# A change to a kernel

A Trainium2 kernel in raw Bass. Each change is traced through the code before it is run; then its result is given, and at the end why.

## The inputs

From the reference program:

~~~python
kernel_name = 'mk_prb_d2_jaxref_r8_5d6802'
~~~

The reference program's inputs, by name, type and shape:

~~~text
L0_attn_x: float32 [2, 512, 256]
L0_attn_rope_cache: float32 [512, 128]
L0_attn_position_ids: int32 [1, 512]
L0_attn_W_qkvz: float32 [256, 12288]
L0_attn_W_ba: float32 [256, 64]
L0_attn_conv_w: float32 [8192, 4]
L0_attn_dt_bias: float32 [32]
L0_attn_A_log: float32 [32]
L0_attn_norm_w: float32 [128]
L0_attn_W_out: float32 [4096, 256]
L0_ffn_w_gate_up: float32 [2048, 256]
L0_ffn_w_proj: float32 [256, 1024]
L1_attn_w_q: float32 [256, 256]
L1_attn_w_k: float32 [256, 64]
L1_attn_w_v: float32 [256, 64]
L1_attn_w_o: float32 [256, 256]
L1_attn_attn_norm_w: float32 [256]
L1_attn_moe_norm_w: float32 [256]
L1_attn_gate_w: float32 [256, 8]
L1_attn_w1: float32 [8, 256, 128]
L1_attn_w3: float32 [8, 256, 128]
L1_attn_w2: float32 [8, 128, 256]
L1_ffn_w1: float32 [1024, 256]
L1_ffn_b1: float32 [1024]
L1_ffn_w2: float32 [256, 1024]
L1_ffn_b2: float32 [256]
~~~

## The kernel

This version passes the check below. Parts that the changes do not touch are left out, as marked.

~~~python
from contextlib import ExitStack
import numpy as np
import concourse.bass as bass
from concourse import mybir
F32 = mybir.dt.float32
BF16 = mybir.dt.bfloat16
I32 = mybir.dt.int32
ALU = mybir.AluOpType
ACT = mybir.ActivationFunctionType
AX = mybir.AxisListType.X
P = 128
B, T, D = 2, 512, 256
KD = D // P
HK, VR, DH = 16, 2, 128
C = 64
NCH = T // C
BLK = (2 + VR) * DH
QKVZ = BLK + VR * DH
HC = VR * NCH
W = HK * VR * NCH
FF = 1024
LN_EPS, L2_EPS, RMS_EPS = 1e-5, 1e-6, 1e-6
NEG_EG, EG, KDEC, BETA, EL0, EL1 = range(6)
KINDS = 6
HEADS, KVH, HD = 16, 4, 16
REP = HEADS // KVH
SLOT = 32
TT = B * T // P
QT = T // P
EXPERTS = 8
Q_PARTS, K_PARTS = (0, 1, 0, 1, 2, 0), (0, 0, 1, 1, 0, 2)
SPLITS = len(Q_PARTS)
USED = SPLITS * HD
class Signal:
    def __init__(self, nc, name, per=1, unit=1):
        self.sem, self.per, self.unit = nc.alloc_semaphore(name, num=min(nc.free_semaphores)), per, unit
    def __call__(self, i=None, k=0):
        return self.sem, self.unit * (k * self.per + (self.per if i is None else i + 1))
def signals(nc, table):
    return {name: Signal(nc, name, abs(per), 1 if per > 0 else 16) for name, per in table.items()}
def stage_end(nc, made):
    ids = sorted(x.sem.num for x in made.values())
    assert ids == list(range(ids[0], ids[0] + len(ids)))
    nc.all_engine_barrier(sems_to_clear=range(ids[0], ids[-1] + 1))
    for x in made.values():
        nc.release_semaphore(x.sem)
class Chain:
    def __init__(self, engine, sig):
        self.engine, self.sig, self.n = engine, sig, 0
    def step(self, instruction):
        instruction.then_inc(self.sig.sem, 1)
        self.n += 1
        self.engine.wait_ge(self.sig.sem, self.n)
        return self.n - 1
def staged(nc, stage):
    return lambda n, shape, dt=F32: stage.enter_context(nc.sbuf_tensor(n, shape, dt))
def weave(*parts):
    live = {i: p for i, p in enumerate(parts) if p}
    at = dict.fromkeys(live, 0)
    while live:
        i = min(live, key=lambda x: live[x][2] + (at[x] + 0.5) / live[x][1] * (live[x][3] - live[x][2]))
        at[i] += 1
        if next(live[i][0], "end") == "end":
            assert at[i] == live[i][1], (live[i], at[i])
            del live[i]
def build(nc, known, a, out):
    bank, pair = psum(nc)
    sb = lambda n, shape, dt=F32: nc.alloc_sbuf_tensor(n, shape, dt)
    dram = lambda n, shape: nc.dram_tensor(n, shape, F32, kind="Internal").ap()
# ... lines 70 to 72 left out
    m["xT"] = sb("xT", [P, KD, NCH, P])
    m["tab"] = sb("tab", [P, HK, KINDS, VR, NCH])
    m["g"], m["gc"] = sb("g", [P, W]), sb("gc", [P, W])
    m["nw"], m["cwall"] = sb("nw", [P, 1]), sb("cwall", [P, (2 + VR) * HK, 4])
    m["stats"] = sb("bn", [P, NCH, 6]), sb("mv", [P, NCH, 2]), sb("rs", [P, 16])
    m["xT_d"] = dram("xT_d", [KD, P, B, T])
# ... lines 79 to 85 left out
    sb = staged(nc, outer)
# ... lines 87 to 108 left out
def psum(nc):
    pair = [nc.alloc_psum_tensor(f"banks{i}", [P, 2, 512], F32) for i in range(4)]
    return [pair[i // 2][:, i % 2, :] for i in range(8)], pair
def prep(nc, a, bank, sb, tmp, m):
# ... lines 113 to 116 left out
    con = lambda n, shape, dt=F32: nc.alloc_sbuf_tensor("c_" + n, shape, dt)
# ... lines 118 to 124 left out
    wba, xn = tmp("wba", [P, KD, 64]), tmp("xn", [P, NCH, D])
    dtb, alog = tmp("dtb", [P, HK * VR]), tmp("alog", [P, HK * VR])
    ta, tm, sp_ = (tmp(n, [P, W]) for n in ("ta", "tm", "sp"))
    four = lambda t: t[:, :].rearrange("p (k h n) -> p k h n", k=HK, h=VR)
    heads = lambda t: t[:, :].rearrange("p (k h) -> p k h", k=HK).unsqueeze(3).to_broadcast([P, HK, VR, NCH])
    ba = bank[2][:, :].rearrange("p (n k c) -> p k c n", n=NCH, k=HK)
    scratch = tab[:, :, :, :, :].rearrange("p k a h n -> p (k a h n)")
    part, col, *t = [scratch[:, i * P:(i + 1) * P].bitcast(I32) for i in range(8)]
    def on_sync(sp):
        for b in range(B):
            sp.dma_start(xa[b * C:(b + 1) * C, :, :], a["L0_attn_x"][b].rearrange("(n i) d -> i n d", i=C)).then_inc(s["px"].sem, 16)
        sp.wait_ge(*s["pxT"]())
        for b in range(B):
            for k in range(KD):
                sp.dma_start(m["xT_d"][k, :, b, :].rearrange("p (n i) -> p n i", i=C), xT[:, k, :, b * C:(b + 1) * C]).then_inc(s["pxTd"].sem, 16)
        sp.wait_ge(*s["pxTd"]())
    def on_gpsimd(pool):
        pool.iota(part[:, :], pattern=[[0, P]], base=0, channel_multiplier=1).then_inc(s["iota"].sem, 1)
        pool.iota(col[:, :], pattern=[[1, P]], base=0, channel_multiplier=0).then_inc(s["iota"].sem, 1)
        pool.wait_ge(*s["pln"](2))
        pool.wait_ge(s["const"].sem, n_const)
        pool.tensor_tensor(rs[:, 0:NCH], rs[:, 0:NCH], c["neghalf"][:, 0:NCH], ALU.pow).then_inc(s["prs"].sem, 1)
# ... lines 147 to 200 left out
        v.wait_ge(*s["pact"](3))
        gate.step(v.tensor_scalar(tab[:, :, NEG_EG, :, :], tab[:, :, EG, :, :], -1.0, None, ALU.mult))
        return ch.n
    def on_tensor(pe):
        pe.wait_ge(*s["pln"](3))
        pe.wait_ge(s["const"].sem, n_const)
        for n in range(NCH):
            if n >= 2:
                pe.wait_ge(*s["pxT"](n - 2))
            for k in range(KD):
                ins = pe.transpose(bank[n % 2][:, k * P:(k + 1) * P], xn[:, n, k * P:(k + 1) * P], c["ident"][:, :])
            ins.then_inc(s["pxTp"].sem, 1)
        pe.wait_ge(*s["pxT"]())
        pe.wait_ge(*s["pwba"]())
        for n in range(NCH):
            for k in range(KD):
                ins = pe.matmul(bank[2][:, n * 64:(n + 1) * 64], xT[:, k, n, :], wba[:, k, :], start=(k == 0), stop=(k == KD - 1))
        ins.then_inc(s["pba"].sem, 1)
        pe.wait_ge(*s["pgate"](5))
        pe.matmul(bank[2][:, 0:W], c["blktri"][:, :], g[:, :], start=True, stop=True)
        pe.matmul(bank[2][:, W:2 * W], c["same"][:, :], g[:, :], start=True, stop=True)
        for b in range(B):
            ins = pe.matmul(bank[3][:, b * W:(b + 1) * W], c["of"][b][:, :], g[:, :], start=True, stop=True)
        ins.then_inc(s["pgsum"].sem, 1)
    def on_scalar(act):
        act.dma_start(wba[:, :, :], a["L0_attn_W_ba"].rearrange("(k p) n -> p k n", p=P)).then_inc(s["pwba"].sem, 16)
        act.dma_start(m["cwall"][:, :, :], a["L0_attn_conv_w"].rearrange("(h p) j -> p h j", p=P)).then_inc(s["psmall"].sem, 16)
        act.dma_start(dtb[:, :], a["L0_attn_dt_bias"].partition_broadcast(P)).then_inc(s["psmall"].sem, 16)
        act.dma_start(alog[:, :], a["L0_attn_A_log"].partition_broadcast(P)).then_inc(s["psmall"].sem, 16)
        act.dma_start(m["nw"][:, :], a["L0_attn_norm_w"].rearrange("(p o) -> p o", o=1)).then_inc(s["psmall"].sem, 16)
        for n in range(NCH):
            act.wait_ge(*s["pxTp"](n))
            for k in range(KD):
                ins = act.copy(xT[:, k, n, :], bank[n % 2][:, k * P:(k + 1) * P])
            ins.then_inc(s["pxT"].sem, 1)
        act.wait_ge(*s["pba"]())
        act.activation(tab[:, :, BETA, :, :], ba[:, :, 0:VR, :], ACT.Sigmoid).then_inc(s["pact"].sem, 1)
        act.wait_ge(*s["pgate"](1))
        act.wait_ge(*s["psmall"]())
        act.activation(alog[:, :], alog[:, :], ACT.Exp)
        act.activation(tm[:, :], tm[:, :], ACT.Exp, scale=-1.0).then_inc(s["pact"].sem, 1)
        act.wait_ge(*s["pgate"](2))
        act.activation(sp_[:, :], tm[:, :], ACT.Ln).then_inc(s["pact"].sem, 1)
        act.wait_ge(*s["pgate"](7))
        act.activation(tab[:, :, KDEC, :, :], four(tm), ACT.Exp)
        act.activation(tab[:, :, EG, :, :], four(gc), ACT.Exp)
        for b, kind in ((0, EL0), (1, EL1)):
            ins = act.activation(tab[:, :, kind, :, :], bank[3][:, b * W:(b + 1) * W].rearrange("p (k h n) -> p k h n", k=HK, h=VR), ACT.Exp)
        ins.then_inc(s["pact"].sem, 1)
    n_const = on_vector(nc.vector)
    on_sync(nc.sync)
    on_gpsimd(nc.gpsimd)
    on_tensor(nc.tensor)
    on_scalar(nc.scalar)
    stage_end(nc, s)
    return c
PREP, REC, OUT = 40, 3 * NCH + 1, 4 + NCH
def gdn(nc, a, c, pair, bank, sb, dram, m):
    s = signals(nc, {
        "wqk": -2, "xsq": -2, "wv": -1, "xsv": -4, "wz": -1, "cm_out": -1, "blk": -8, "tu_out": -2, "base": -16, "wo": -1,
        "proj": 4, "Ep": 1, "Tp": 4, "KQ": 2, "zp": 4, "P2a_p": 2, "T16_p": 2, "U16_p": 2, "P2b_p": 1, "Ub_p": 1, "vT": 4,
        "KSp": 8, "TR": 8, "SUp": 8, "AV": 8, "oTp": 4, "wout": 4,
        "tap0": 4, "Y": 4, "Eexp": 1, "sqn": 4, "kT": 2, "z": 4, "P2a": 2, "UBlo": 1, "P2b": 1, "QSs": 8, "V2": 8, "V0": 8, "ssq": 8, "oT": 4,
        "gt": 1, "Esub": 1, "Emin": 1, "tap": 12, "norm": 5, "CM": 2, "sub": 31, "T16": 2, "U16": 2, "vn": 4, "UBhi": 1,
        "S0": 1, "R": 8, "S": 8, "o": 8, "ms": 1, "y": 4, "E": 1, "nrm": 1, "nEs": 1, "rq": 1, "zq": 1, "TU0": 2, "Sd": 8, "osz": 8, "rn": 1, "ogn": 2,
        "at0": 4, "tb0": 2})
    tab, g, gc, cw = m["tab"], m["g"], m["gc"], m["cwall"]
    xT, yacc = m["xT"], m["yacc"]
    two = lambda n, shape: [sb(f"{n}{i}", shape) for i in range(2)]
    wqk, wv = sb("wqk", [P, 2, KD, BLK]), sb("wv", [P, KD, BLK])
    wz, wo = sb("wz", [P, KD, VR * DH]), sb("wo", [P, VR, D])
    xs = sb("xs", [P, KD, 3, B, P])
    Yc = sb("Yc", [P, 2, B, T])
    Yqk, Yv = two("Yqk", [P, 2, NCH, B, C]), sb("Yv", [P, VR, NCH, B, C])
    kt, sq = two("kt", [P, NCH, DH]), sb("sq", [P, HC, C])
    nq, nk, nrm, rq, ink = (sb(n, [P, NCH]) for n in ("nq", "nk", "nrm", "rq", "ink"))
    skd, sk, nsk = two("skd", [P, VR, NCH]), sb("sk", [P, VR, NCH]), sb("nsk", [P, VR, NCH])
    vn, sz = two("vn", [P, NCH, VR, DH]), two("sz", [P, NCH, VR, DH])
    gt, E, CM = (sb(n, [P, VR, NCH, C]) for n in ("gt", "E", "CM"))
    AT, UB = two("AT", [P, VR, NCH, P]), two("UB", [P, HC, P])
    blk, tb, ub, tmp16 = (sb(n, [P, 16, 16]) for n in ("blk", "tb", "ub", "tmp16"))
    St, Sd = sb("St", [P, B, VR, DH]), sb("Sd", [P, B, VR, DH])
    R, QS, V0, V2 = (sb(n, [P, VR, DH]) for n in ("R", "QS", "V0", "V2"))
    og, ss, rn = two("og", [P, NCH, VR, DH]), two("ss", [P, HC]), two("rn", [P, HC])
    oT, junk = sb("oT", [P, VR, 2, P]), sb("junk", [P, VR, DH])
    cm_d, t_d, u_d = dram("cm_d", [P, HC, C]), dram("t_d", [P, 16, 16]), dram("u_d", [P, 16, 16])
    by_head = lambda t: t[:, :, :, :].rearrange("p h n i -> p (h n) i")
    Tn, U, P2, CMf = sq[:, :, :], by_head(E), by_head(gt), by_head(CM)
    P2b = gt[:, 0, :, :].rearrange("p n i -> p (n i)").rearrange("p (m i) -> p m i", i=32)
    Wq = a["L0_attn_W_qkvz"].rearrange("(k p) (h n) -> p k h n", p=P, n=QKVZ)
    Wo = a["L0_attn_W_out"].rearrange("(k h p) n -> p k h n", p=P, h=VR)
    of_head = lambda t, k: t[:, k * HC:(k + 1) * HC]
    six = lambda t: t.unsqueeze(2).to_broadcast([P, HC, C])
    rows_of = lambda mask, n=HC: c[mask][:, :].unsqueeze(1).to_broadcast([P, n, C])
    conv_w = lambda k, t: cw[:, (k, k + HK, k * VR + 2 * HK, k * VR + 2 * HK + 1)[t], :]
    pR, pV, pS = bank[5], bank[6], (bank[7][:, 0:256], bank[6][:, 256:512])
    chunks = lambda b_: b_.rearrange("p (m i) -> p m i", i=C)
    def sp_load_qk(sp, k):
        if k:
            sp.wait_ge(*s["proj"](1, k - 1))
        sp.dma_start(wqk[:, 0, :, :], Wq[:, :, k // 4, 0:BLK]).then_inc(s["wqk"].sem, 16)
        sp.dma_start(wqk[:, 1, :, :], Wq[:, :, k // 4 + 4, 0:BLK]).then_inc(s["wqk"].sem, 16)
        for b in range(B):
            sp.dma_start(xs[:, :, 0, b, :], m["xT_d"][:, :, b, (k % 4) * P:(k % 4 + 1) * P].rearrange("k p t -> p k t")).then_inc(s["xsq"].sem, 16)
    def sp_load_v(sp, k):
        if k:
            sp.wait_ge(*s["proj"](3, k - 1))
            sp.wait_ge(*s["zp"](3, k - 1))
        sp.dma_start(wv[:, :, :], Wq[:, :, k // 2 + 8, 0:BLK]).then_inc(s["wv"].sem, 16)
        for b in range(B):
            for v in range(VR):
                t0 = (k % 2) * 2 * P + v * P
                sp.dma_start(xs[:, :, 1 + v, b, :], m["xT_d"][:, :, b, t0:t0 + P].rearrange("k p t -> p k t")).then_inc(s["xsv"].sem, 16)
        sp.dma_start(wz[:, :, :], Wq[:, :, k, BLK:QKVZ]).then_inc(s["wz"].sem, 16)
    def sp_prepare(sp, k):
        for _ in range(6):
            yield
        if k + 1 < HK:
            sp_load_qk(sp, k + 1)
        for _ in range(12):
            yield
        sp.wait_ge(*s["CM"](1, k))
        sp.dma_start(cm_d, by_head(CM)).then_inc(s["cm_out"].sem, 16)
        sp.wait_ge(*s["cm_out"](0, k))
        if k:
            sp.wait_ge(*s["sub"](30, k - 1))
        for i in range(8):
            b, q = divmod(i, 4)
            r0 = b * C + q * 16
            sp.dma_start(blk[i * 16:(i + 1) * 16, :, :], cm_d[r0:r0 + 16, :, q * 16:(q + 1) * 16].rearrange("j m i -> m j i")).then_inc(s["blk"].sem, 16)
        for _ in range(7):
            yield
        sp.wait_ge(*s["sub"](30, k))
        sp.dma_start(t_d, tb[:, :, :]).then_inc(s["tu_out"].sem, 16)
        sp.dma_start(u_d, ub[:, :, :]).then_inc(s["tu_out"].sem, 16)
        sp.wait_ge(*s["tu_out"](1, k))
        sp.wait_ge(*s["TU0"](1, k))
        for i in range(8):
            b, q = divmod(i, 4)
            r0 = b * C + q * 16
            for dst, own in ((Tn, t_d), (U, u_d)):
                sp.dma_start(dst[r0:r0 + 16, :, q * 16:(q + 1) * 16], own[i * 16:(i + 1) * 16, :, :].rearrange("m i c -> i m c")).then_inc(s["base"].sem, 16)
        if k + 1 < HK:
            sp_load_v(sp, k + 1)
        for _ in range(14):
            yield
    def sp_finish(sp, k):
        if k:
            sp.wait_ge(*s["wout"](3, k - 1))
        sp.dma_start(wo[:, :, :], Wo[:, k, :, :]).then_inc(s["wo"].sem, 16)
        for _ in range(OUT - 1):
            yield
    def pe_project(pe, k, t):
        x_at, wt = (0, wqk[:, t, :, :]) if t < 2 else (t - 1, wv[:, :, :])
        pe.wait_ge(*(s["wqk"](1, k) if t < 2 else s["wv"](0, k)))
        pe.wait_ge(*(s["xsq"](1, k) if t < 2 else s["xsv"](3, k)))
        if t == 0 and k:
            pe.wait_ge(*s["vn"](3, k - 1))
        elif t == 1:
            pe.wait_ge(*s["Esub"](0, k))
        elif t == 2:
            pe.wait_ge(*s["sqn"](1, k))
        elif t == 3:
            pe.wait_ge(*s["CM"](1, k))
            pe.wait_ge(*s["sqn"](3, k))
        for b in range(B):
            for d in range(KD):
                ins = pe.matmul(pair[t % 2][:, b, :], xs[:, d, x_at, b, :], wt[:, d, :], start=(d == 0), stop=(d == KD - 1))
        ins.then_inc(s["proj"].sem, 1)
    def pe_z(pe, k, r):
        pe.wait_ge(*s["wz"](0, k))
        pe.wait_ge(*(s["z"](r - 1, k) if r else s["CM"](0, k)))
        for u in range(2):
            for d in range(KD):
                ins = pe.matmul(bank[4][:, u * 256:(u + 1) * 256], xT[:, d, 2 * r + u, :], wz[:, d, :], start=(d == 0), stop=(d == KD - 1))
        ins.then_inc(s["zp"].sem, 1)
    def pe_by_token(pe, k, t):
        pe.wait_ge(*s["Y"](t, k))
        pe.wait_ge(*s["tap"](3 * t + 2, k))
        for half in range(2):
            for u in range(4):
                ins = pe.transpose(bank[2 * t + half][:, u * P:(u + 1) * P], Yqk[k % 2][:, t, half * 4 + u, :, :].rearrange("p b i -> p (b i)"), c["ident"][:, :])
            ins.then_inc(s["Tp"].sem, 1)
    def pe_scores(pe, k, half):
        for u in range(4):
            n = half * 4 + u
            for b in range(B):
                ins = pe.matmul(bank[(4, 3)[half]][b * C:(b + 1) * C, u * P:(u + 1) * P], Yqk[k % 2][:, 1, n, b, :], Yqk[k % 2][:, 0:2, n, b, :], start=True, stop=True)
        ins.then_inc(s["KQ"].sem, 1)
    def pe_turn_v(pe, k, r):
        if r == 0:
            pe.wait_ge(*s["Y"](3, k))
            pe.wait_ge(*s["tap"](11, k))
        if r >= 2:
            pe.wait_ge(*s["vn"](r - 2, k))
        for u in range(2):
            for h in range(VR):
                ins = pe.transpose(bank[r % 2][:, (2 * u + h) * P:(2 * u + h + 1) * P], Yv[:, h, 2 * r + u, :, :].rearrange("p b i -> p (b i)"), c["ident"][:, :])
        ins.then_inc(s["vT"].sem, 1)
    def pe_pairs(pe, signal, lhs, rhs, r):
        for j in range(8):
            for b in range(B):
                bp = slice(b * C, (b + 1) * C)
                ins = pe.matmul(bank[2 + r][bp, j * C:(j + 1) * C], lhs[bp, r * 8 + j, :], rhs[bp, r * 8 + j, :], start=True, stop=True)
        ins.then_inc(s[signal].sem, 1)
    def pe_prepare(pe, k):
        pe_project(pe, k, 0)
        yield
        yield
        pe.wait_ge(*s["gt"](0, k))
        if k:
            pe.wait_ge(*s["UBhi"](0, k - 1))
        for h in range(VR):
            ins = pe.matmul(bank[2 + h], c["same"][:, :], gt[:, h, :, :], start=True, stop=True)
        ins.then_inc(s["Ep"].sem, 1)
        for _ in range(3):
            yield
        pe_project(pe, k, 1)
        yield
        pe_by_token(pe, k, 0)
# ... lines 421 to 470 left out
        yield
        pe_turn_v(pe, k, 3)
        yield
        pe.wait_ge(*s["U16"](1, k))
        for i in range(HC):
            for b in range(B):
                lo = b * C
                ins = pe.matmul(bank[2][lo + 32:lo + 64, i * 32:(i + 1) * 32], CMf[lo:lo + 32, i, 32:64], Tn[lo:lo + 32, i, 0:32], start=True, stop=True)
        ins.then_inc(s["P2b_p"].sem, 1)
        yield
        pe.wait_ge(*s["P2b"](0, k))
        for i in range(HC):
            for b in range(B):
                lo, hi = b * C, b * C + 32
                ins = pe.matmul(bank[3][lo:lo + 32, i * 32:(i + 1) * 32], P2b[hi:hi + 32, i, :], U[hi:hi + 32, i, 32:64], start=True, stop=True)
        ins.then_inc(s["Ub_p"].sem, 1)
        yield
    def pe_recur(pe, k):
        Y, U_, A_, K_ = Yqk[k % 2], UB[k % 2], AT[k % 2], kt[k % 2]
        pe.wait_ge(*s["UBhi"](0, k))
        pe.wait_ge(*s["UBlo"](0, k))
        pe.wait_ge(*s["S0"](0, k))
        for n in range(NCH):
            if n:
                pe.wait_ge(*s["S"](n - 1, k))
                pe.wait_ge(*s["o"](n - 1, k))
            elif k:
                pe.wait_ge(*s["o"](7, k - 1))
            for t, at in ((1, 0), (0, 256)):
                for b in range(B):
                    ins = pe.matmul(pR[b * C:(b + 1) * C, at:at + 256], Y[:, t, n, b, :], St[:, b, :, :], start=True, stop=True)
            ins.then_inc(s["KSp"].sem, 1)
            yield
            pe.wait_ge(*s["R"](n, k))
            if n or k:
                pe.wait_ge(*s["V0"](8 * k + n - 1))
            for h in range(VR):
                ins = pe.matmul(pV[:, h * DH:(h + 1) * DH], U_[:, h * NCH + n, :], R[:, h, :], start=True, stop=True)
            ins.then_inc(s["TR"].sem, 1)
            yield
            pe.wait_ge(*s["V0"](n, k))
            for b in range(B):
                bp = slice(b * C, (b + 1) * C)
                ins = pe.matmul(pS[b], K_[bp, n, :], V2[bp, :, :], start=True, stop=True)
            ins.then_inc(s["SUp"].sem, 1)
            pe.wait_ge(*s["QSs"](n, k))
            for h in range(VR):
                ins = pe.matmul(pR[:, h * DH:(h + 1) * DH], A_[:, h, n, :], V0[:, h, :], start=True, stop=True)
            ins.then_inc(s["AV"].sem, 1)
            yield
    def pe_finish(pe, k):
        yield
        yield
        yield
        pe.wait_ge(*s["wo"](0, k))
        pe.wait_ge(*s["z"](3, min(k + 2, HK - 1)))
        for r in range(NCH // 2):
            pe.wait_ge(*s["ogn"](r // 2, k))
            if r:
                pe.wait_ge(*s["y"](r - 1, k))
            elif k:
                pe.wait_ge(*s["y"](3, k - 1))
            for h in range(VR):
                for u in range(2):
                    ins = pe.transpose(bank[4][:, (2 * h + u) * P:(2 * h + u + 1) * P], og[k % 2][:, 2 * r + u, h, :], c["ident"][:, :])
            ins.then_inc(s["oTp"].sem, 1)
            yield
            pe.wait_ge(*s["oT"](r, k))
            for u in range(2):
                for h in range(VR):
                    ins = pe.matmul(bank[4][:, u * 256:(u + 1) * 256], oT[:, h, u, :], wo[:, h, :], start=(h == 0), stop=(h == VR - 1))
            ins.then_inc(s["wout"].sem, 1)
            yield
    def act_first_tap(act, k, t):
        act.wait_ge(*s["proj"](t, k))
        if t >= 2:
            act.wait_ge(*s["Y"](t - 2, k))
        act.activation(Yc[:, t % 2, :, :], pair[t % 2][:, :, :], ACT.Copy, scale=conv_w(k, t)[:, 3:4]).then_inc(s["tap0"].sem, 1)
    def act_silu(act, k, t):
        act.wait_ge(*s["tap"](3 * t + 2, k))
        if t == 0 and k >= 2:
            act.wait_ge(*s["KSp"](7, k - 2))
        if t == 2 and k:
            act.wait_ge(*s["vT"](3, k - 1))
        dst = Yqk[k % 2][:, t] if t < 2 else Yv[:, t - 2]
        for b in range(B):
            ins = act.activation(dst[:, :, b, :], Yc[:, t % 2, b, :].rearrange("p (n i) -> p n i", i=C), ACT.Silu)
        ins.then_inc(s["Y"].sem, 1)
    def act_squares(act, k, t, half):
        act.wait_ge(*s["Tp"](2 * t + half, k))
        if t == 0 and half == 0 and k:
            act.wait_ge(*s["rq"](0, k - 1))
            act.wait_ge(*s["P2b_p"](0, k - 1))
        elif t:
            act.wait_ge(*s["sqn"](half, k))
        for u in range(4):
            n = half * 4 + u
            ins = act.activation(sq[:, 2 * n:2 * n + 2, :].rearrange("p m i -> p (m i)"), bank[2 * t + half][:, u * P:(u + 1) * P], ACT.Square, accum_out=(nq, nk)[t][:, n:n + 1])
        ins.then_inc(s["sqn"].sem, 1)
    def act_z(act, k, r):
        act.wait_ge(*s["zp"](r, k))
        if r == 0 and k >= 2:
            act.wait_ge(*s["osz"](7, k - 2))
        act.activation(sz[k % 2][:, 2 * r:2 * r + 2, :, :], bank[4].rearrange("p (n h d) -> p n h d", n=2, h=VR), ACT.Silu).then_inc(s["z"].sem, 1)
    def act_prepare(act, k):
        yield
        act_first_tap(act, k, 0)
        for _ in range(4):
            yield
        act_silu(act, k, 0)
        yield
        act_first_tap(act, k, 1)
        act.wait_ge(*s["Emin"](0, k))
        act.activation(by_head(E), by_head(E), ACT.Exp).then_inc(s["Eexp"].sem, 1)
        yield
        act_squares(act, k, 0, 0)
        yield
        act_squares(act, k, 0, 1)
        yield
        yield
        act_silu(act, k, 1)
        yield
        yield
        act_squares(act, k, 1, 0)
        yield
        act_squares(act, k, 1, 1)
        yield
        if k >= 2:
            act.wait_ge(*s["SUp"](7, k - 2))
        for half in range(2):
            act.copy(kt[k % 2][:, half * 4:half * 4 + 4, :], bank[2 + half].rearrange("p (n d) -> p n d", d=DH)).then_inc(s["kT"].sem, 1)
        for _ in range(5):
            yield
        act_first_tap(act, k, 2)
        yield
        act_z(act, k, 0)
        yield
        act_first_tap(act, k, 3)
        yield
        yield
        act_z(act, k, 1)
# ... lines 612 to 641 left out
    def act_squared(act, k, n):
        act.wait_ge(*s["osz"](n, k))
        if n or k:
            act.wait_ge(*s["ssq"](8 * k + n - 1))
        for h in range(VR):
            ins = act.activation(junk[:, h, :], og[k % 2][:, n, h, :], ACT.Square, accum_out=ss[k % 2][:, n * VR + h:n * VR + h + 1])
        ins.then_inc(s["ssq"].sem, 1)
    def act_recur(act, k):
# ... lines 650 to 652 left out
        for n in range(NCH):
# ... lines 654 to 657 left out
            for h in range(VR):
                ins = act.activation(QS[:, h, :], pR[:, 256 + h * DH:256 + (h + 1) * DH], ACT.Copy, scale=tab[:, k, EG, h, n:n + 1])
            ins.then_inc(s["QSs"].sem, 1)
            act.wait_ge(*s["TR"](n, k))
            if n or k:
                act.wait_ge(*s["AV"](8 * k + n - 1))
            for h in range(VR):
                ins = act.activation(V2[:, h, :], pV[:, h * DH:(h + 1) * DH], ACT.Copy, scale=skd[k % 2][:, h, n:n + 1])
            ins.then_inc(s["V2"].sem, 1)
            act.copy(V0[:, :, :], pV[:, 0:256].rearrange("p (h d) -> p h d", h=VR)).then_inc(s["V0"].sem, 1)
# ... lines 668 to 672 left out
    def act_finish(act, k):
        yield
        yield
        yield
        for r in range(NCH // 2):
            act.wait_ge(*s["oTp"](r, k))
            if r or k:
                act.wait_ge(*s["wout"](4 * k + r - 1))
            act.activation(oT[:, :, :, :], bank[4].rearrange("p (h n t) -> p h n t", h=VR, n=2), ACT.Copy, scale=m["nw"][:, 0:1]).then_inc(s["oT"].sem, 1)
            yield
            yield
    def v_taps(v, k, t, js):
        for j in js:
            v.wait_ge(*(s["tap0"](t, k) if j == 1 else s["tap"](3 * t + j - 2, k)))
            y = Yc[:, t % 2, :, j:T]
            v.scalar_tensor_tensor(y, pair[t % 2][:, :, 0:T - j], conv_w(k, t)[:, 3 - j:4 - j], y, ALU.mult, ALU.add).then_inc(s["tap"].sem, 1)
    def v_decayed(v, k, half):
        src = bank[(4, 3)[half]].rearrange("p (n t i) -> p n t i", t=2, i=C)
        v.wait_ge(*s["KQ"](half, k))
        rows = slice(half * 4, half * 4 + 4)
        for h in range(VR):
            v.tensor_tensor(CM[:, h, rows, :], src[:, :, 1, :], E[:, h, rows, :], ALU.mult)
            for b in range(B):
                bp = slice(b * C, (b + 1) * C)
                ins = v.tensor_tensor(AT[k % 2][bp, h, rows, bp], src[bp, :, 0, :], E[bp, h, rows, :], ALU.mult)
        ins.then_inc(s["CM"].sem, 1)
    def v_substitute(v, k, rows):
        for i in rows:
            t3 = tmp16[:, 0:i, 0:i]
            v.tensor_tensor(t3, blk[:, 0:i, i].unsqueeze(1).to_broadcast([P, i, i]), tb[:, 0:i, 0:i].rearrange("p j c -> p c j"), ALU.mult).then_inc(s["sub"].sem, 1)
            v.wait_ge(*s["sub"](2 * i - 2, k))
            v.tensor_reduce(tb[:, i, 0:i], t3, AX, ALU.add).then_inc(s["sub"].sem, 1)
            v.wait_ge(*s["sub"](2 * i - 1, k))
    def v_masked(v, k, name, dst, mask, r):
        v.wait_ge(*s[name + "_p"](r, k))
        v.copy_predicated(dst[:, r * 8:r * 8 + 8, :], rows_of(mask, 8), chunks(bank[2 + r])).then_inc(s[name].sem, 1)
    def v_scale(v, k, r):
        v.wait_ge(*s["vT"](r, k))
        if r == 0:
            v.wait_ge(*s["nrm"](0, k))
            if k >= 2:
                v.wait_ge(*s["R"](7, k - 2))
        v.tensor_tensor(vn[k % 2][:, 2 * r:2 * r + 2, :, :].rearrange("p n h d -> p n (h d)"), bank[r % 2].rearrange("p (n e) -> p n e", n=2),
                        nrm[:, 2 * r:2 * r + 2].unsqueeze(2).to_broadcast([P, 2, VR * DH]), ALU.mult).then_inc(s["vn"].sem, 1)
    def v_prepare(v, k):
        yield
# ... lines 719 to 743 left out
        v.wait_ge(*s["sqn"](3, k))
        v.tensor_scalar(nq[:, :], nq[:, :], L2_EPS, float(DH), ALU.add, ALU.mult)
        v.tensor_scalar(nk[:, :], nk[:, :], L2_EPS, None, ALU.add).then_inc(s["norm"].sem, 1)
        yield
# ... lines 748 to 815 left out
    def v_recur(v, k):
# ... lines 817 to 822 left out
        for n in range(NCH):
# ... lines 824 to 826 left out
            for h in range(VR):
                ins = v.scalar_tensor_tensor(R[:, h, :], pR[:, h * DH:(h + 1) * DH], tab[:, k, NEG_EG, h, n:n + 1], vn[k % 2][:, n, h, :], ALU.mult, ALU.add)
            ins.then_inc(s["R"].sem, 1)
            yield
# ... lines 831 to 840 left out
    def v_finish(v, k):
        v.wait_ge(*s["ssq"](7, k))
        v.tensor_scalar(ss[k % 2][:, :], ss[k % 2][:, :], 1.0 / DH, RMS_EPS, ALU.mult, ALU.add).then_inc(s["ms"].sem, 1)
        yield
        yield
        yield
        for r in range(NCH // 2):
            yield
            v.wait_ge(*s["wout"](r, k))
            ya = yacc[:, 2 * r:2 * r + 2, :].rearrange("p n d -> p (n d)")
            v.tensor_tensor(ya, ya, bank[4], ALU.add).then_inc(s["y"].sem, 1)
            yield
    def pool_prepare(pool, k):
# ... lines 854 to 881 left out
        pool.wait_ge(*s["rq"](0, k))
        pool.tensor_tensor(zf, zf, rq[:, :].unsqueeze(2).to_broadcast([P, NCH, VR * DH]), ALU.mult).then_inc(s["zq"].sem, 1)
        for _ in range(13):
            yield
    def pool_osz(pool, k, n):
        pool.wait_ge(*s["o"](n, k))
        pool.tensor_tensor(og[k % 2][:, n, :, :], og[k % 2][:, n, :, :], sz[k % 2][:, n, :, :], ALU.mult).then_inc(s["osz"].sem, 1)
    def pool_recur(pool, k):
        pool.wait_ge(*s["zq"](0, k))
        for n in range(NCH):
# ... lines 892 to 895 left out
            for b in range(B):
                ins = pool.tensor_tensor(Sd[:, b, :, :], St[:, b, :, :], tab[:, k, EL0 + b, :, n].unsqueeze(2).to_broadcast([P, VR, DH]), ALU.mult)
            ins.then_inc(s["Sd"].sem, 1)
            if n:
# ... lines 900 to 904 left out
    def pool_finish(pool, k):
        pool.wait_ge(*s["ms"](0, k))
        pool.tensor_tensor(rn[k % 2][:, :], ss[k % 2][:, :], c["neghalf"][:, 0:HC], ALU.pow).then_inc(s["rn"].sem, 1)
        yield
        pool.wait_ge(*s["rn"](0, k))
        ogr = og[k % 2][:, :, :, :].rearrange("p n h d -> p (n h) d")
        for half in range(2):
            rows = slice(half * NCH, (half + 1) * NCH)
            pool.tensor_tensor(ogr[:, rows, :], ogr[:, rows, :], rn[k % 2][:, rows].unsqueeze(2).to_broadcast([P, NCH, DH]), ALU.mult).then_inc(s["ogn"].sem, 1)
            yield
        for _ in range(NCH):
            yield
    def sp_recur(sp, k):
        for _ in range(REC - 1):
            yield
    def turns(engine, prepare, recur, finish):
        for k in range(-1, HK + 1):
            weave((recur(engine, k), REC, 0.03, 1.0) if 0 <= k < HK else None,
                  (prepare(engine, k + 1), PREP, 0.0, 1.0) if k + 1 < HK else None,
                  (finish(engine, k - 1), OUT, 0.66, 1.0) if k >= 1 else None)
    def on_sync(sp):
        sp_load_qk(sp, 0)
        sp_load_v(sp, 0)
        turns(sp, sp_prepare, sp_recur, sp_finish)
    def on_vector(v):
        v.memset(tb[:, :, :], 0.0).then_inc(s["tb0"].sem, 1)
        v.wait_ge(*s["tb0"](0))
        for i in range(16):
            ins = v.memset(tb[:, i, i:i + 1], 1.0)
        ins.then_inc(s["tb0"].sem, 1)
        v.wait_ge(*s["tb0"](1))
        v.wait_ge(*s["at0"]())
        turns(v, v_prepare, v_recur, v_finish)
    def on_gpsimd(pool):
        for i in range(2):
            pool.memset(AT[i][:, :, :, :], 0.0).then_inc(s["at0"].sem, 1)
            pool.memset(UB[i][:, :, :], 0.0).then_inc(s["at0"].sem, 1)
        turns(pool, pool_prepare, pool_recur, pool_finish)
    def on_scalar(act):
        act.wait_ge(*s["at0"]())
        turns(act, act_prepare, act_recur, act_finish)
    def on_tensor(pe):
        turns(pe, pe_prepare, pe_recur, pe_finish)
# ... lines 948 to 953 left out
ROUNDS = TT // 2
def ffn_signals(nc, name, gated):
    return signals(nc, {f"{name}_{n}": per for n, per in
                        {"xs": 2, "hid": 8 if gated else 4, "act": 4, "biased": 4, "h": 4, "mid": 2, "tr": 4, "hT": 4, "down": 2, "add": 2, "ms": 2, "r": 2}.items()})
def ffn_copies(pool, s, name, xs, xT, i, u, n_hid):
    if i:
        pool.wait_ge(*s[f"{name}_hid"](n_hid * u + n_hid - 1, i - 1))
    pool.tensor_copy(xs[u][:, :, :], xT[:, :, 2 * i + u, :]).then_inc(s[f"{name}_xs"].sem, 1)
def ffn_hidden(pe, s, name, bk, xs, w1, i, u, n_hid):
    pe.wait_ge(*s[f"{name}_xs"](u, i))
    if i:
        pe.wait_ge(*s[f"{name}_add"](u, i - 1))
    for q in range(n_hid):
        for k in range(KD):
            ins = pe.matmul(bk[q][:, :], xs[u][:, k, :], w1[:, k, q * 512:(q + 1) * 512], start=(k == 0), stop=(k == KD - 1))
        ins.then_inc(s[f"{name}_hid"].sem, 1)
def ffn_leave(pe, s, name, c, bk, src, hT, w2, i, u):
    pe.wait_ge(*s[f"{name}_mid"](u, i))
    for q in range(2):
        for v in range(4):
            j = q * 4 + v
            ins = pe.transpose(bk[q][:, v * P:(v + 1) * P], src[:, j * P:(j + 1) * P], c["ident"][:, :])
        ins.then_inc(s[f"{name}_tr"].sem, 1)
    for j in range(8):
        if j % 4 == 0:
            pe.wait_ge(*s[f"{name}_hT"](2 * u + j // 4, i))
        ins = pe.matmul(bk[2][:, 0:D], hT[:, j, :], w2[:, j, :], start=(j == 0), stop=(j == 7))
    ins.then_inc(s[f"{name}_down"].sem, 1)
def ffn_turned(act, s, name, bk, hT, i, u):
    for q in range(2):
        act.wait_ge(*s[f"{name}_tr"](2 * u + q, i))
        if q == 0 and i:
            act.wait_ge(*s[f"{name}_down"](u, i - 1))
        act.copy(hT[:, q * 4:(q + 1) * 4, :], bk[q][:, :].rearrange("p (v t) -> p v t", v=4)).then_inc(s[f"{name}_hT"].sem, 1)
def ffn_silu(act, s, name, bk, hs, i, u):
    for q in range(2):
        act.wait_ge(*s[f"{name}_hid"](4 * u + q, i))
        if i:
            act.wait_ge(*s[f"{name}_h"](2 * u + 1, i - 1))
        act.activation(hs[:, q * 512:(q + 1) * 512], bk[q][:, :], ACT.Silu).then_inc(s[f"{name}_act"].sem, 1)
def ffn_gated(v, s, name, bk, hs, h, i, u):
    for q in range(2):
        v.wait_ge(*s[f"{name}_act"](2 * u + q, i))
        v.wait_ge(*s[f"{name}_hid"](4 * u + q + 2, i))
        if i:
            v.wait_ge(*s[f"{name}_tr"](2 * u + 1, i - 1))
        v.tensor_tensor(h[:, q * 512:(q + 1) * 512], hs[:, q * 512:(q + 1) * 512], bk[q + 2][:, :], ALU.mult).then_inc(s[f"{name}_h"].sem, 1)
def ffn_added(v, s, name, bk, yacc, i, u):
    v.wait_ge(*s[f"{name}_down"](u, i))
    y = yacc[:, 2 * i + u, :]
    v.tensor_tensor(y, y, bk[2][:, 0:D], ALU.add).then_inc(s[f"{name}_add"].sem, 1)
def pe_transposed(pe, s, tag, c, bank, groups):
    for r, (ins8, _) in enumerate(groups):
        if r >= 2:
            pe.wait_ge(*s[tag + "_e"](r - 2))
        for u, src in enumerate(ins8):
            ins = pe.transpose(bank[r % 2].bitcast(BF16)[:, u * P:(u + 1) * P], src, c["identb"][:, :])
        ins.then_inc(s[tag + "_t"].sem, 1)
def act_transposed(act, s, tag, bank, groups):
    for r, (_, out) in enumerate(groups):
        act.wait_ge(*s[tag + "_t"](r))
        act.copy(out, bank[r % 2].bitcast(BF16).rearrange("p (u t) -> p u t", u=8)).then_inc(s[tag + "_e"].sem, 1)
# ... lines 1016 to 1034 left out
    def on_sync(sp):
        sp.dma_start(wf[:, 0:16, :], a["L0_ffn_w_gate_up"].rearrange("(t p) d -> p t d", p=P)).then_inc(s["f0w"].sem, 16)
        for t in range(2):
            sp.dma_start(wf[:, 16 + 4 * t:20 + 4 * t, :].rearrange("p u d -> p (u d)"), a["L0_ffn_w_proj"][t * P:(t + 1) * P, :]).then_inc(s["f0w"].sem, 16)
# ... lines 1039 to 1075 left out
    def on_tensor(pe):
        pe.wait_ge(*s["f0q"](10))
        pe_transposed(pe, s, "f0", c, bank, groups)
        pe.wait_ge(*s["f0_e"]())
        for i in range(ROUNDS):
            for u in range(2):
                ffn_hidden(pe, s, "f0", banks[u], xs, w1, i, u, 4)
            for u in range(2):
                ffn_leave(pe, s, "f0", c, banks[u], buf[u][1], buf[u][2], w2, i, u)
    def on_gpsimd(pool):
        for i in range(ROUNDS):
            for u in range(2):
                ffn_copies(pool, s, "f0", xs, m["xT"], i, u, 4)
            for u in range(2):
                pool.wait_ge(*s["f0_ms"](u, i))
                if i:
                    pool.wait_ge(*s["f0_add"](u, i - 1))
                pool.tensor_tensor(rt[:, u:u + 1], ssq[:, u:u + 1], c["neghalf"][:, 0:1], ALU.pow).then_inc(s["f0_r"].sem, 1)
# ... lines 1094 to 1099 left out
def shape_constants():
    inv = 1.0 / 10000.0 ** (np.arange(HD // 2, dtype=np.float32) / np.float32(HD // 2))
    ang = np.arange(T, dtype=np.float32)[:, None] * inv[None, :].astype(np.float32)
    return {"rope_cos": np.cos(ang).astype(np.float32), "rope_sin": np.sin(ang).astype(np.float32)}
def pe_turned(pe, s, tag, c, bank, src, after=None):
    for t in range(TT):
        if t >= 2:
            pe.wait_ge(*s[tag + "_e"](t - 2))
        for k in range(KD):
            ins = pe.transpose(bank[t % 2][:, k * P:(k + 1) * P], src[:, t, k * P:(k + 1) * P], c["ident"][:, :])
        ins.then_inc(s[tag + "_t"].sem, 1)
def act_turned(act, s, tag, bank, dst, scale=None):
    for t in range(TT):
        act.wait_ge(*s[tag + "_t"](t))
        for k in range(KD):
            pt = bank[t % 2][:, k * P:(k + 1) * P]
            ins = act.copy(dst[:, k, t, :], pt) if scale is None else act.activation(dst[:, k, t, :], pt, ACT.Copy, scale=scale[:, k:k + 1])
        ins.then_inc(s[tag + "_e"].sem, 1)
def v_rms(v, s, tag, x, sq, r):
    v.wait_ge(*s[tag + "_sq"]())
    v.tensor_reduce(r[:, 0:TT], sq[:, :, :], AX, ALU.add).then_inc(s[tag + "_ms"].sem, 1)
    v.wait_ge(*s[tag + "_ms"](0))
    v.tensor_scalar(r[:, 0:TT], r[:, 0:TT], 1.0 / D, LN_EPS, ALU.mult, ALU.add).then_inc(s[tag + "_ms"].sem, 1)
    v.wait_ge(*s[tag + "_r"]())
    for i in range(TT):
        ins = v.tensor_scalar(sq[:, i, :], x[:, i, :], r[:, i:i + 1], None, ALU.mult)
    ins.then_inc(s[tag + "_x"].sem, 1)
def pool_rms(pool, s, tag, x, sq, r, c):
    pool.tensor_tensor(sq[:, :, :], x[:, :, :], x[:, :, :], ALU.mult).then_inc(s[tag + "_sq"].sem, 1)
    pool.wait_ge(*s[tag + "_ms"](1))
    pool.tensor_tensor(r[:, 0:TT], r[:, 0:TT], c["neghalf"][:, 0:TT], ALU.pow).then_inc(s[tag + "_r"].sem, 1)
def layer1_in(nc, a, c, bank, am, m):
# ... lines 1132 to 1135 left out
    bn, mv, rs = m["stats"]
    wqkv, wo = am("wqkv", [P, KD, D + 2 * KVH * HD]), am("l1_wo", [P, KD, D])
    cos, sin = am("cos", [P, QT, HD // 2]), am("sin", [P, QT, HD // 2])
    an, mn, b2, gw = am("an", [P, KD]), am("mn", [P, KD]), am("b2", [P, D]), am("gw", [P, KD, EXPERTS])
# ... lines 1140 to 1147 left out
    def on_sync(sp):
        sp.dma_start(xa[:, :, :], m["x1_d"].rearrange("b (q p) d -> p (b q) d", p=P)).then_inc(s["l1x"].sem, 16)
        for name, c0, c1 in (("w_q", 0, D), ("w_k", D, D + KVH * HD), ("w_v", D + KVH * HD, D + 2 * KVH * HD)):
            sp.dma_start(wqkv[:, :, c0:c1], a["L1_attn_" + name].rearrange("(k p) n -> p k n", p=P)).then_inc(s["l1w"].sem, 16)
        sp.wait_ge(*s["l1wo"]())
        sp.wait_ge(*s["l1gw"]())
    def on_scalar(act):
# ... lines 1155 to 1159 left out
        act.dma_start(b2[:, :], a["L1_ffn_b2"].partition_broadcast(P)).then_inc(s["l1s"].sem, 16)
        act.dma_start(wo[:, :, :], a["L1_attn_w_o"].rearrange("(k p) n -> p k n", p=P)).then_inc(s["l1wo"].sem, 16)
        act.dma_start(gw[:, :, :], a["L1_attn_gate_w"].rearrange("(k p) n -> p k n", p=P)).then_inc(s["l1gw"].sem, 16)
        act_turned(act, s, "xT", bank, xT)
# ... lines 1164 to 1172 left out
    def on_vector(v):
# ... lines 1174 to 1189 left out
        for t in range(TT):
            v.wait_ge(*s["qkv"](t))
            if t:
                v.wait_ge(*s["rope"](t - 1))
            both = bank[4 + t % 2][:, 0:(HEADS + KVH) * HD].rearrange("p (h e two) -> p h e two", e=HD // 2, two=2)
            cs = cos[:, t % QT, :].unsqueeze(1).to_broadcast([P, HEADS + KVH, HD // 2])
            sn = sin[:, t % QT, :].unsqueeze(1).to_broadcast([P, HEADS + KVH, HD // 2])
# ... lines 1197 to 1263 left out
    stage_end(nc, s)
    return {"qb": qb, "qs": qs, "kT": kT, "vp": vp, "by_query": by_query, "by_key": by_key, "wo": wo, "mn": mn, "b2": b2, "gw": gw, "hx": hx, "r8": r8}
def attention(nc, c, pair, bank, am, m, t_):
    s = signals(nc, {"qs": 1, "qTt": 8, "qTe": 8, "sc": 16, "mx": 16, "nm": 6, "e": 16, "ex": 16, "pv": 8, "oTe": 2, "oTt": 2, "rec": 2, "on": 2})
    qb, qs, kT, vp, by_query, by_key = (t_[n] for n in ("qb", "qs", "kT", "vp", "by_query", "by_key"))
    qT = am("qT", [P, KVH, TT, P], BF16)
    mx, nm = am("mx", [P, TT, KVH]), am("nm", [P, TT, KVH])
    pt, oT = am("ptile", [P, 2, KVH, T]), am("l1_oT", [P, T])
    rec, ao = am("rec", [P, QT, KVH]), am("ao", [P, TT, REP, KVH, HD])
    t_["ao"] = ao
    def on_gpsimd(pool):
        for j in range(REP):
            if j:
                pool.wait_ge(*s["qTt"](7, j - 1))
            for i, part in enumerate(Q_PARTS):
                ins = pool.tensor_copy(qs[:, :, :, i * HD:(i + 1) * HD], qb[:, part, :, j * KVH * HD:(j + 1) * KVH * HD].rearrange("p t (g e) -> p t g e", g=KVH))
            ins.then_inc(s["qs"].sem, 1)
    def pe_turn_q(pe, j, go):
        for g in range(KVH):
            if g >= 2 or go:
                pe.wait_ge(*s["qTe"](4 * go + g - 2, j))
            for t in range(TT):
                ins = pe.transpose(bank[4 + g % 2].bitcast(BF16)[:, t * P:(t + 1) * P], qs[:, t, g, :], c["identb"][:, :])
            ins.then_inc(s["qTt"].sem, 1)
    def pe_values(pe, j, t):
        b, kt = divmod(t, QT)
        for g in range(KVH):
            if g % 2 == 0:
                pe.wait_ge(*s["ex"](2 * t + g // 2, j))
            ins = pe.matmul(bank[6 + b][g * SLOT:(g + 1) * SLOT, kt * P:T], vp[:, t, g, :], pt[:, t % 2, g, 0:T - kt * P],
                            start=(kt == 0), stop=(kt == QT - 1), skip_group_check=True)
        ins.then_inc(s["pv"].sem, 1)
    def pe_leave(pe, j, b):
        pe.wait_ge(*s["oTe"](b, j))
        if b:
            pe.wait_ge(*s["on"](0, j))
        else:
            pe.wait_ge(*s["qTe"](7, j))
        for u in range(QT):
            ins = pe.transpose(bank[5][:, u * P:(u + 1) * P], oT[:, u * P:(u + 1) * P], c["ident"][:, :])
        ins.then_inc(s["oTt"].sem, 1)
    def on_tensor(pe):
        for j in range(REP):
# ... lines 1307 to 1326 left out
            for b in range(B):
                for kt in range(QT):
                    t = b * QT + kt
                    width = T - kt * P
                    for gp in range(2):
# ... lines 1332 to 1338 left out
                        ins.then_inc(s["e"].sem, 1)
                    if kt == 0 and j:
                        pe.wait_ge(*s["oTe"](b, j - 1))
                    if t:
                        pe_values(pe, j, t - 1)
                    if kt == 0 and b:
                        pe_leave(pe, j, 0)
            pe_values(pe, j, TT - 1)
            pe_leave(pe, j, 1)
    def act_leave(act, j, b):
        act.wait_ge(*s["pv"]((b + 1) * QT - 1, j))
        if b or j:
            act.wait_ge(*s["oTt"](2 * j + b - 1))
        act.copy(oT[:, :], bank[6 + b][:, :]).then_inc(s["oTe"].sem, 1)
    def on_scalar(act):
        for j in range(REP):
# ... lines 1355 to 1403 left out
def layer1_mid(nc, c, bank, am, m, t_):
    s = signals(nc, {"aon": 1, "ao_t": TT, "ao_e": TT, "wo_": TT, "xm": TT, "y0": 1, "mr_sq": 1, "mr_ms": 2, "mr_r": 1, "mr_x": 1, "mT_t": TT, "mT_e": TT,
                     "gate": 1, "bf": 2, "gt_": 20, "g3": 1})
    xa, xn, hT, yacc, sc = m["xa"], m["xn"], m["hT"], m["yacc"], m["gates"]
    wo, gw, mn, b2, hx, r8, ao = (t_[n] for n in ("wo", "gw", "mn", "b2", "hx", "r8", "ao"))
    aon = am("aon", [P, TT, D])
    lg, sel, red = am("lg", [P, TT, EXPERTS]), am("sel", [P, TT, EXPERTS]), am("red", [P, TT])
    cmp1, cmp2 = am("cmp1", [P, TT, EXPERTS, EXPERTS]), am("cmp2", [P, TT, EXPERTS, EXPERTS])
    before = am("before", [P, EXPERTS, EXPERTS])
    NE = TT * EXPERTS
# ... lines 1414 to 1428 left out
    def on_tensor(pe):
        pe.wait_ge(*s["aon"]())
        pe_turned(pe, s, "ao", c, bank, aon)
        for t in range(TT):
# ... lines 1433 to 1435 left out
            for k in range(KD):
                ins = pe.matmul(bank[2 + t % 2][:, 0:D], hT[:, k, t, :], wo[:, k, :], start=(k == 0), stop=(k == KD - 1))
            ins.then_inc(s["wo_"].sem, 1)
        pe.wait_ge(*s["mr_x"]())
# ... lines 1440 to 1445 left out
    def on_scalar(act):
        act_turned(act, s, "ao", bank, hT)
        act.wait_ge(*s["wo_"]())
        act_turned(act, s, "mT", bank, hT, mn)
        act.wait_ge(*s["gt_"](2))
        act.activation(sc[:, :, :], lg[:, :, :], ACT.Exp).then_inc(s["g3"].sem, 1)
# ... lines 1452 to 1486 left out
    def on_sync(sp):
        for k in range(KD):
            for i, name in enumerate(("w1", "w3")):
                sp.dma_start(w13[:, k, i, :, :], a["L1_attn_" + name][:, k * P:(k + 1) * P, :].rearrange("e p i -> p e i")).then_inc(s["mw13"].sem, 16)
        sp.dma_start(w2[:, :, :], a["L1_attn_w2"].rearrange("e p d -> p e d")).then_inc(s["mw2"].sem, 16)
    def on_tensor(pe):
        pe.wait_ge(*s["mw13"]())
        pe.wait_ge(*s["mw2"]())
        for i in range(ROUNDS):
            for u in range(2):
                ffn_hidden(pe, s, "mo", banks[u], xs, w1, i, u, 4)
            for u in range(2):
                ffn_leave(pe, s, "mo", c, banks[u], buf[u][1], buf[u][2], w2, i, u)
    def on_scalar(act):
        for i in range(ROUNDS):
            for u in range(2):
                ffn_silu(act, s, "mo", banks[u], buf[u][0], i, u)
            for u in range(2):
                ffn_turned(act, s, "mo", banks[u], buf[u][2], i, u)
    def on_vector(v):
        for i in range(ROUNDS):
            for u in range(2):
                ffn_gated(v, s, "mo", banks[u], buf[u][0], buf[u][1], i, u)
            for u in range(2):
                ffn_added(v, s, "mo", banks[u], m["yacc"], i, u)
    def on_gpsimd(pool):
        for i in range(ROUNDS):
            for u in range(2):
                ffn_copies(pool, s, "mo", xs, m["hT"], i, u, 4)
            for u in range(2):
                pool.wait_ge(*s["mo_h"](2 * u + 1, i))
                h8 = buf[u][1][:, :].rearrange("p (e n) -> p e n", e=EXPERTS)
                pool.tensor_tensor(h8, h8, m["gates"][:, 2 * i + u, :].unsqueeze(2).to_broadcast([P, EXPERTS, P]), ALU.mult).then_inc(s["mo_mid"].sem, 1)
# ... lines 1520 to 1537 left out
    def on_sync(sp):
        sp.dma_start(wf[0].rearrange("p (t d) -> p t d", d=D), a["L1_ffn_w1"].rearrange("(t p) d -> p t d", p=P)).then_inc(s["f1w1"].sem, 16)
        sp.dma_start(wf[1].rearrange("p (t f) -> p t f", t=2), a["L1_ffn_w2"].rearrange("(t p) f -> p t f", p=P)).then_inc(s["f1w2"].sem, 16)
    def on_gpsimd(pool):
        pool.memset(ones[:, :], 1.0).then_inc(s["ones"].sem, 1)
        for i in range(ROUNDS):
            for u in range(2):
                ffn_copies(pool, s, "f1", xs, m["xT"], i, u, 2)
# ... lines 1546 to 1569 left out
    def on_scalar(act):
        act.dma_start(b1[:, :], a["L1_ffn_b1"].partition_broadcast(P)).then_inc(s["f1b"].sem, 16)
        act_transposed(act, s, "f1", bank, groups)
        for i in range(ROUNDS):
            for u in range(2):
                for q in range(2):
                    act.wait_ge(*s["f1_biased"](2 * u + q, i))
                    part = buf[u][0][:, q * 512:(q + 1) * 512]
                    ins = act.activation(part, part, ACT.Gelu)
                ins.then_inc(s["f1_mid"].sem, 1)
            for u in range(2):
                ffn_turned(act, s, "f1", banks[u], buf[u][2], i, u)
    def on_tensor(pe):
        pe.wait_ge(*s["ones"]())
        pe.wait_ge(*s["f1abs"]())
        pe.matmul(bank[0][:, 0:2], ones[:, :], s2[:, 0:2], start=True, stop=True).then_inc(s["f1sum"].sem, 1)
        pe.wait_ge(*s["f1q"](3))
        pe_transposed(pe, s, "f1", c, bank, groups)
        pe.wait_ge(*s["f1_e"]())
        for i in range(ROUNDS):
            for u in range(2):
                ffn_hidden(pe, s, "f1", banks[u], xs, w1T, i, u, 2)
            for u in range(2):
                ffn_leave(pe, s, "f1", c, banks[u], buf[u][0], buf[u][2], w2T, i, u)
# ... lines 1594 to 1599 left out
_INS = ["L0_attn_x", "L0_attn_W_qkvz", "L0_attn_W_ba", "L0_attn_conv_w", "L0_attn_dt_bias", "L0_attn_A_log",
# ... lines 1601 to 1603 left out
def kernel(**inputs):
# ... lines 1605 to 1608 left out
    def program(known):
        nc = _bacc.Bacc("TRN2", target_bir_lowering=False, num_devices=1)
        args = {n[3:]: nc.dram_tensor(n, v.shape, mybir.dt.from_np(v.dtype), kind="ExternalInput").ap() for n, v in arrays.items()}
        out = nc.dram_tensor("out", (B, T, D), F32, kind="ExternalOutput").ap()
        return nc, build(nc, known, args, out)
# ... lines 1614 to 1618 left out
~~~

## The check

Each version is built for the chip and then run in the instruction-level simulator with its race detector on. The run must end, and the outputs must be finite and agree with the reference within bounds. A version can fail by a data race, a semaphore race, a deadlock, NaN or inf, wrong values, a read of memory that it has not written, or a refusal by the build. The simulator fills memory that was never written with NaN and refuses most reads of bytes that still belong to an earlier tile.

## Change 1, to the kernel above

~~~diff
--- before.py
+++ after.py
@@ -268,7 +268,7 @@
     xT, yacc = m["xT"], m["yacc"]
     two = lambda n, shape: [sb(f"{n}{i}", shape) for i in range(2)]
     wqk, wv = sb("wqk", [P, 2, KD, BLK]), sb("wv", [P, KD, BLK])
-    wz, wo = sb("wz", [P, KD, VR * DH]), sb("wo", [P, VR, D])
+    wz, wo = sb("wz", [P, KD, VR * DH]), two("wo", [P, VR, D])
     xs = sb("xs", [P, KD, 3, B, P])
     Yc = sb("Yc", [P, 2, B, T])
     Yqk, Yv = two("Yqk", [P, 2, NCH, B, C]), sb("Yv", [P, VR, NCH, B, C])
@@ -302,6 +302,12 @@
         sp.dma_start(wqk[:, 1, :, :], Wq[:, :, k // 4 + 4, 0:BLK]).then_inc(s["wqk"].sem, 16)
         for b in range(B):
             sp.dma_start(xs[:, :, 0, b, :], m["xT_d"][:, :, b, (k % 4) * P:(k % 4 + 1) * P].rearrange("k p t -> p k t")).then_inc(s["xsq"].sem, 16)
+        if k:
+            sp_load_out(sp, k - 1)
+    def sp_load_out(sp, k):
+        if k >= 2:
+            sp.wait_ge(*s["wout"](3, k - 2))
+        sp.dma_start(wo[k % 2][:, :, :], Wo[:, k, :, :]).then_inc(s["wo"].sem, 16)
     def sp_load_v(sp, k):
         if k:
             sp.wait_ge(*s["proj"](3, k - 1))
@@ -345,9 +351,8 @@
         for _ in range(14):
             yield
     def sp_finish(sp, k):
-        if k:
-            sp.wait_ge(*s["wout"](3, k - 1))
-        sp.dma_start(wo[:, :, :], Wo[:, k, :, :]).then_inc(s["wo"].sem, 16)
+        if k == HK - 2:
+            sp_load_out(sp, HK - 1)
         for _ in range(OUT - 1):
             yield
     def pe_project(pe, k, t):
@@ -538,7 +543,7 @@
             pe.wait_ge(*s["oT"](r, k))
             for u in range(2):
                 for h in range(VR):
-                    ins = pe.matmul(bank[4][:, u * 256:(u + 1) * 256], oT[:, h, u, :], wo[:, h, :], start=(h == 0), stop=(h == VR - 1))
+                    ins = pe.matmul(bank[4][:, u * 256:(u + 1) * 256], oT[:, h, u, :], wo[k % 2][:, h, :], start=(h == 0), stop=(h == VR - 1))
             ins.then_inc(s["wout"].sem, 1)
             yield
     def act_first_tap(act, k, t):
~~~

### Trace

1. The hunks, in order.
 - `wo` goes from one SBUF tensor [P, 2, 256] to a list of two through `two`. That adds 2 x 256 x 4 = 2048 bytes per partition.
 - `sp_load_qk(sp, k)` gains, for k >= 1, a trailing `sp_load_out(sp, k - 1)`. The new helper waits `wout(3, k - 2)` when k >= 2 and issues the DMA into `wo[k % 2]`, incrementing `wo` by 16.
 - `sp_finish` loses its wait `wout(3, k - 1)` and its DMA. It issues only the load for head 15, when k == 14.
 - `pe_finish` reads `wo[k % 2]` as the moving operand.

2. Names and operands. `two` is defined on the line above its new use and returns F32 tensors. `sp_load_out` is a closure defined before any call runs. The matmul operand `wo[k % 2][:, h, :]` is [128, 256] in SBUF, within the 512-column limit, and writes half of bank 4 as before. The space total cannot be formed because allocations are left out, but growth is 2 KiB.

3. Is each head loaded exactly once? `sp_prepare(sp, h)` calls `sp_load_qk(sp, h + 1)` for h = 0..14, giving `sp_load_out(h)` for heads 0..14. The initial `sp_load_qk(sp, 0)` loads none. `sp_finish(sp, 14)` loads 15. That makes 16 loads in order 0..15, and `wo(0, k)` asks for 16(k + 1). The numbers agree.

4. Overwriting a buffer: the load of head h into `wo[h % 2]` waits `wout(3, h - 2)`, the last reader of that buffer. The data hazard is closed by that wait.

5. Removed block: `sp_finish(k)` waited `wout(3, k - 1)`. It ran in turn k + 1 (`finish(engine, k - 1)` in `turns`), while PE issued `wout(3, k - 1)` in turn k, one turn earlier. The new wait has to be placed the same way. `sp_prepare(h)` runs in turn h - 1 and now waits `wout(3, h - 2)`. `pe_finish(h - 2)` also runs in turn h - 1. Producer and waiter are thus in the same turn.

6. First trips on SP.
 - Turn -1: `sp_prepare(0)` calls `sp_load_qk(1)`, which calls `sp_load_out(0)`, with no wout wait.
 - Turn 0: `sp_prepare(1)` gives `sp_load_out(1)`, again with no wout wait.
 - Turn 1: `sp_prepare(2)` reaches item 6 (position 6.5/40 = 0.1625) and calls `sp_load_qk(3)`, then `sp_load_out(2)`, which waits `wout(3, 0)`, value 4.
 Everything after it on SP waits too: `dma_start(cm_d, ...)` for head 2, the eight `blk` DMAs, `t_d`, `u_d`, and the sixteen `base` DMAs that write `Tn` and `U`.

7. Where does PE issue `wout(3, 0)`? In turn 1, from `pe_finish(0)`, span 0.66..1.0, OUT = 4 + 8 = 12 items. Items 0..2 are empty, items 3 and 4 are r = 0, 5 and 6 r = 1, 7 and 8 r = 2, item 9 transposes for r = 3, and item 10 issues `wout` for r = 3. Item 10 has key 0.66 + 10.5/12 x 0.34 = 0.9575.

8. Which items of `pe_prepare(2)` precede it? PREP is 40, and `weave` asserts that count. Item 39 is the end, item 38 the `Ub_p` group, item 37 the `P2b_p` group. Item 37 has key 37.5/40 = 0.9375, below 0.9575. PE therefore meets `pe.wait_ge(*s["U16"](1, k))` with k = 2 and the `P2b_p` matmuls before the fourth `wout` group of head 0.

9. Do those matmuls need the blocked DMAs? They read `Tn[lo:lo + 32, i, 0:32]`. Its diagonal 16x16 blocks are written by the `base` DMAs (`dst[r0:r0 + 16, :, q * 16:(q + 1) * 16]`). The waits on `base` and `blk` lie in left-out parts of `pe_prepare` and `v_prepare`. Their exact place need not be guessed: `base` is the only semaphore that those DMAs raise, and the printed kernel passes a race detector, so the printed read of `Tn` is ordered after them, likely through that signal. For head 2 the signal must pass 48 DMAs x 16 = 768, and only 32 have been issued (512).

10. The cycle closes: SP waits `wout(3, 0)` before issuing cm, blk and base of head 2. PE issues `wout(3, 0)` only after the `P2b_p` matmuls of head 2, which need base of head 2. PE matmuls start and complete in program order, as the Trainium skill says in its TensorE page, so no later group overtakes them. No other instruction increments `wout`.

11. Could slack elsewhere break the cycle? The SP wait depends only on its program position. Running other engines faster does not move either queue, and a DMA behind a waiting sequencer is not issued. The same pairing recurs for h = 3..14, so turn 1 is merely the first case.

12. Semaphore `wo`, question: can two loads be in flight on it? Load 1 in turn 0 is issued with no wait on `wo`; the only waiter is `pe.wait_ge(*s["wo"](0, k))` in `pe_finish(0)`, turn 1. The Trainium skill's DMA page warns that increments of two DMAs sharing a semaphore can fill a count before the first has landed. Here, though, SP waits for `cm_out(0, 0)`, the count of a DMA behind load 0 on its queue, before it issues load 1, so the wait for 16 is not met by a mixture of loads 0 and 1.

13. Which is met first? The `wo` wait is item 3 of `pe_finish(0)`, key 0.66 + 3.5/12 x 0.34 = 0.759. SP stops at 0.1625. Vector needs `blk` of head 2 to complete `sub(30, 2)`, which SP awaits at its item 25 (about 0.64), so Vector would plausibly stall near the middle of turn 1. Its queue also carries `R` of head 1, for which PE waits in `pe_recur(1)`. PE then probably stops before 0.759 and never evaluates the `wo` wait. The exact Vector position is left out.

14. Weighing: the cycle through `wout(3, 0)` and base of head 2 exists on every schedule, from the queue orders. The forecast is a hang in turn 1, when SP waits for head 0's output projection before feeding head 2's preparation.

Verdict before the run: it deadlocks (chance of passing: 3 in 100).

### Result

The version deadlocked.

~~~text
DeadlockException: Deadlock detected!
simulate(): machine quiescent with 9 timeline(s) still parked — deadlock:
  Core 0: PE waits for DVE, DVE waits for SP, SP waits for PE.
  Core 0: PE is stuck at I-9928 (EventSemaphore, just before kernel.py:506): S (Sem154) is 12 and must be >= 13. DVE I-1580 (TensorTensor, kernel.py:840) would add 1, but comes 23 instructions after I-1536, where DVE is stuck; 115 more instructions would add to it.
  Core 0: DVE is stuck at I-1536 (EventSemaphore, just before kernel.py:707): blk (Sem106) is 256 and must be >= 384. SP I-395 (DMACopy, kernel.py:336) would add 16, but comes 3 instructions after I-390, where SP is stuck; 111 more instructions would add to it.
  Core 0: SP is stuck at I-390 (DMACopy, kernel.py:310): wout (Sem126) is 0 and must be >= 4. PE I-10005 (Matmult, kernel.py:546) would add 1, but comes 66 instructions after I-9928, where PE is stuck; 63 more instructions would add to it.
  Core 0: ACT is stuck at I-6377 (Activation, kernel.py:579): zp (Sem114) is 11 and must be >= 12. PE I-9938 (Matmult, kernel.py:380) would add 1, but comes 9 instructions after I-9928, where PE is stuck; 52 more instructions would add to it.
  Core 0: PL is stuck at I-5129 (TensorTensor, kernel.py:902): S (Sem154) is 12 and must be >= 13. DVE I-1580 (TensorTensor, kernel.py:840) would add 1, but comes 23 instructions after I-1536, where
~~~

## Trying a fix

Steps 6 and 10 found it: SP holds at `wout` 0 of 4, so DVE lacks `blk` 384 and PE stops at `S` 13. Each load needs the turn after its `wout`. For step 12's shared `wo` count, load k - 1 is also awaited before load k.

~~~diff
--- before.py
+++ after.py
@@ -303,9 +303,11 @@
         for b in range(B):
             sp.dma_start(xs[:, :, 0, b, :], m["xT_d"][:, :, b, (k % 4) * P:(k % 4 + 1) * P].rearrange("k p t -> p k t")).then_inc(s["xsq"].sem, 16)
-        if k:
-            sp_load_out(sp, k - 1)
+        if k >= 2:
+            sp_load_out(sp, k - 2)
     def sp_load_out(sp, k):
         if k >= 2:
             sp.wait_ge(*s["wout"](3, k - 2))
+        if k:
+            sp.wait_ge(*s["wo"](0, k - 1))
         sp.dma_start(wo[k % 2][:, :, :], Wo[:, k, :, :]).then_inc(s["wo"].sem, 16)
     def sp_load_v(sp, k):
@@ -352,6 +354,6 @@
             yield
     def sp_finish(sp, k):
-        if k == HK - 2:
-            sp_load_out(sp, HK - 1)
+        if HK - 3 <= k < HK - 1:
+            sp_load_out(sp, k + 1)
         for _ in range(OUT - 1):
             yield
~~~

Head h now loads in turn h, and `wout(3, h - 2)` belongs to turn h - 1. For heads 0 to 13, `proj(1, h + 1)`, already awaited by SP, follows that group on PE. `sp_finish` loads heads 14 and 15, so the count stays sixteen. The added wait orders each load's increments after the previous load's. It needs only a DMA already issued. Space is unchanged; a fault hidden by the hang is the remaining risk, judged small. Chance of passing: 93 in 100.

The patched version passed the check.

The pass confirms that the hang is gone and the `wo` wait harmless; that wait was not tested alone, and no chip ran it. The patch cures the fault and keeps two buffers, but loads heads 0 to 14 a turn later than the change did, and each load after the first now waits for the previous one. In the forecast, "For heads 0 to 13" is false for heads 0 and 1, which await no `wout` group. "Each load needs the turn after its `wout`" is too strict: by the printed lines, a load late in the same turn, behind every DMA that PE needs before that `wout`, would also close no cycle.

## Why change 1 failed

A wait holds back everything behind it on its queue, as the message shows for SP. PE cannot let the releasing group overtake either: by the Trainium skill's TensorE page, matmuls start and complete in program order. Before the change, `sp_finish` waited for `wout` one turn after PE issued it, with that turn's other DMAs already issued. A chip would hang too; not run.

The trace in hindsight. The forecast was right. A detail of step 2 is false: `two` is defined two lines above its new use, not on the line above. Steps 5 to 7 decided it, with step 10 closing a cycle. That cycle, through `base` and the `P2b_p` matmuls, is implied by the code but was not the one reached: PE stopped earlier, at position 0.03 + 15.5/25 x 0.97 = 0.631, on `S`. Step 13 foresaw this route through `blk` and the Vector queue, resting on left-out Vector lines; it named `R` as the signal that PE would miss, and the message shows `S`. Step 9 also rested on left-out waits for `base`. PE never reached the `wo` wait of step 12, so the failing run does not test that wait. In the patched version `sp.wait_ge(*s["wo"](0, k - 1))` precedes each later load.

To carry over. When a wait, such as a prefetch's wait for its buffer, moves earlier on an in-order queue, place the wait and its releasing instruction by turn and position, and check that nothing queued behind the wait is needed before the release.
